# Reordering of loads, transposes, abs sums, ternarisation and pair sums across the engine queues in the conditioning phase

A Trainium2 kernel in raw Bass, reviewed for correctness before it was run.

## The reference

~~~python
import numpy as np
import jax
import jax.numpy as jnp
def _softmax(x, axis=-1):
    return jax.nn.softmax(x, axis=axis)
def _gelu(x):
    return jax.nn.gelu(x, approximate=True)
def _silu(x):
    return jax.nn.silu(x)
def _sigmoid(x):
    return jax.nn.sigmoid(x)
def _layernorm(x, axis=-1, eps=1e-05):
    m = jnp.mean(x, axis=axis, keepdims=True)
    v = jnp.var(x, axis=axis, keepdims=True)
    return (x - m) / jnp.sqrt(v + eps)
def _scatter_add(tgt, idx, src, axis=0):
    return tgt.at[idx].add(src)
def _segment_sum(src, seg, n):
    return jax.ops.segment_sum(src, seg, n)
kernel_name = 'mk_adaln_ffn_d1_seqx_r2_b1612b'
def setup_inputs(seed: int=0):
    np.random.seed(seed)
    _w = jnp.asarray
    def _rec_inputs():
        import jax
        import jax.numpy as jnp
        _rk = jax.random.key(seed)
        x = 7.22e-05 + 1 * jax.random.normal(jax.random.fold_in(_rk, 1), (2, 2048, 512), jnp.float32)
        _lenS = 2048 - jax.random.randint(jax.random.fold_in(_rk, 7), (2,), 0, max(1, 2048 // 4) + 1, jnp.int32)
        _lenS2 = 2048 - jax.random.randint(jax.random.fold_in(_rk, 8), (2,), 0, max(1, 2048 // 4) + 1, jnp.int32)
        cond_8 = jax.random.uniform(jax.random.fold_in(_rk, 11), (2, 8), jnp.float32, 0.0, 0.999837)
        return (x, cond_8)
    x, cond_8 = _rec_inputs()
    def _L0_cond_setup():
        import jax, jax.numpy as jnp
        import numpy as np
        key = jax.random.key(seed)
        k1, k2, k3, k4, k5 = jax.random.split(key, 5)
        B, N, T, O, G = (32, 128, 512, 512, 8)
        x = jax.random.normal(k1, (B, N, T), dtype=jnp.float32)
        y = jax.random.uniform(k2, (B, G), dtype=jnp.float32)
        weight = jax.random.normal(k3, (G, O, T), dtype=jnp.float32) * (1.0 / np.sqrt(T))
        mask = jax.random.uniform(k4, (O, T), dtype=jnp.float32)
        bias = jax.random.normal(k5, (O,), dtype=jnp.float32)
        return {'x': x, 'y': y, 'weight': weight, 'mask': mask, 'bias': bias}
    _L0_cond_all = _L0_cond_setup()
    _L0_cond_in = {k: v for k, v in _L0_cond_all.items() if k in ('weight', 'mask', 'bias')}
    del _L0_cond_all
    def _L0_ffn_setup():
        import jax, jax.numpy as jnp
        import numpy as np
        HIDDEN = 512
        INNER = 2048
        def _weight_quant(w):
            scale = 1.0 / jnp.clip(jnp.mean(jnp.abs(w)), 1e-05)
            wq = jnp.clip(jnp.round(w * scale), -1.0, 1.0) / scale
            return w + jax.lax.stop_gradient(wq - w)
        def _act_quant(x):
            scale = 127.0 / jnp.clip(jnp.max(jnp.abs(x), axis=-1, keepdims=True), 1e-05)
            xq = jnp.clip(jnp.round(x * scale), -128.0, 127.0) / scale
            return x + jax.lax.stop_gradient(xq - x)
        def _bitlinear(x, w):
            return jnp.einsum('bsi,oi->bso', _act_quant(x), _weight_quant(w))
        key = jax.random.key(seed)
        k0, k1, k2, k3 = jax.random.split(key, 4)
        x = jax.random.normal(k0, (4, 1024, HIDDEN), dtype=jnp.float32)
        w_gate = jax.random.normal(k1, (INNER, HIDDEN), dtype=jnp.float32) / np.sqrt(HIDDEN)
        w_up = jax.random.normal(k2, (INNER, HIDDEN), dtype=jnp.float32) / np.sqrt(HIDDEN)
        w_down = jax.random.normal(k3, (HIDDEN, INNER), dtype=jnp.float32) / np.sqrt(INNER)
        return {'x': x, 'w_gate': w_gate, 'w_up': w_up, 'w_down': w_down}
    _L0_ffn_all = _L0_ffn_setup()
    _L0_ffn_in = {k: v for k, v in _L0_ffn_all.items() if k in ('w_gate', 'w_up', 'w_down')}
    del _L0_ffn_all
    return {'x': x, 'cond_8': cond_8, 'L0_cond_weight': _L0_cond_in['weight'], 'L0_cond_mask': _L0_cond_in['mask'], 'L0_cond_bias': _L0_cond_in['bias'], 'L0_ffn_w_gate': _L0_ffn_in['w_gate'], 'L0_ffn_w_up': _L0_ffn_in['w_up'], 'L0_ffn_w_down': _L0_ffn_in['w_down']}
def reference(x, cond_8, L0_cond_weight, L0_cond_mask, L0_cond_bias, L0_ffn_w_gate, L0_ffn_w_up, L0_ffn_w_down):
    import jax
    import jax.numpy as jnp
    def _L0_cond_ref(x, y, weight, mask, bias):
        import jax, jax.numpy as jnp
        import numpy as np
        masked_w = weight * mask[None, :, :]
        w_bot = jnp.einsum('bg,got->bot', y, masked_w)
        return jnp.einsum('bnt,bot->bno', x, w_bot) + bias
    def _L0_ffn_ref(x, w_gate, w_up, w_down):
        import jax, jax.numpy as jnp
        import numpy as np
        HIDDEN = 512
        INNER = 2048
        def _weight_quant(w):
            scale = 1.0 / jnp.clip(jnp.mean(jnp.abs(w)), 1e-05)
            wq = jnp.clip(jnp.round(w * scale), -1.0, 1.0) / scale
            return w + jax.lax.stop_gradient(wq - w)
        def _act_quant(x):
            scale = 127.0 / jnp.clip(jnp.max(jnp.abs(x), axis=-1, keepdims=True), 1e-05)
            xq = jnp.clip(jnp.round(x * scale), -128.0, 127.0) / scale
            return x + jax.lax.stop_gradient(xq - x)
        def _bitlinear(x, w):
            return jnp.einsum('bsi,oi->bso', _act_quant(x), _weight_quant(w))
        gate = jax.nn.silu(_bitlinear(x, w_gate))
        up = _bitlinear(x, w_up)
        return _bitlinear(gate * up, w_down)
    x = x + _L0_ffn_ref(_L0_cond_ref(x, cond_8, L0_cond_weight, L0_cond_mask, L0_cond_bias), L0_ffn_w_gate, L0_ffn_w_up, L0_ffn_w_down)
    return x
_drawn_inputs = setup_inputs
def setup_inputs(seed=0):
    import zlib
    import numpy as np
    out = dict(_drawn_inputs(seed))
    spreads = {}
    factors = {}
    for name, (base, spread) in spreads.items():
        noise = np.random.default_rng([zlib.crc32(name.encode()), seed]).standard_normal(out[name].shape)
        drawn = base * np.exp(spread * noise) if base else spread * noise
        out[name] = jnp.asarray(drawn.astype(out[name].dtype))
    for name, factor in factors.items():
        out[name] = (out[name] * factor).astype(out[name].dtype)
    return out
~~~

## The kernel before

This version passed the check below.

Parts that the change does not touch are left out, as marked.

~~~python
from contextlib import ExitStack
import concourse.bass as bass
from concourse import mybir
F32 = mybir.dt.float32
BF16 = mybir.dt.bfloat16
F16 = mybir.dt.float16
ALU = mybir.AluOpType
ACT = mybir.ActivationFunctionType
AX = mybir.AxisListType
P = 128
BATCH, SEQ, HID, INNER, G = 2, 2048, 512, 2048, 8
TILES = BATCH * SEQ // P
HALF = TILES // BATCH
KH = HID // P
CH = INNER // 512
KI = INNER // P
PIECES = 4
T16 = P // G
BLOCKS = P // T16
EARLY = 6
FIRST = 3
XSLOTS = 8
LATE = TILES - 2
HSLOTS = 3
QSLOTS = 4
PLAIN = 8
SEEDED = 16
PAIR0 = SEEDED // 2
PAIR_END = LATE // 2
COND_C = 6
SUM_TILE = 10
SUM_PAIR = {9: 1, 12: 2}
SUM_BANK = (6, 7, 7)
ROUND = 12582912.0
QMAX = 127.0
FLOOR = 1e-5
GATE, UP, MIX = 4, 0, 6
A, B, GA, GB, LAST = 2, 3, (4, 6), (5, 7), (6, 7, UP)
GFIRST = 3
GROUPS = HALF - GFIRST
GSTEP = 2 * GFIRST
LATE_SLICES = {(0, 1): (0, 0), (0, 3): (0, 1), (1, 0): (0, 2), (1, 1): (0, 3), (1, 3): (1, 0), (2, 0): (1, 1),
               (2, 1): (1, 2), (2, 2): (1, 3)}
PAIRS = HALF - 1
NB = HID // 2
def cond_bank(t):
    if PLAIN <= t < SEEDED:
        return (t - PLAIN) % 6
    return t % 8 if t < PLAIN or t >= LATE else 2 * ((t // 2 - 7) % 3) + t % 2
def tiles_read(t):
    return t + 1 if t < PLAIN else PLAIN + t - LATE + 1
def pair_banks(r):
    return cond_bank(2 * r), cond_bank(2 * r + 1)
KB = KI // 2
QBUF = 4
LOOP = range(2, 7)
def build(nc, xT, x, y_col, wcond, mask, bias, w_gate, w_up, w_down, out):
    with ExitStack() as ctx:
        def sb(name, shape, dt):
            return ctx.enter_context(nc.sbuf_tensor(name, shape, dt))
        def sem(name):
            return ctx.enter_context(nc.semaphore(name))
        tern_gate = sb("tern_gate", [P, CH, KH, 512], F16)
        tern_up = sb("tern_up", [P, CH, KH, 512], F16)
        tern_down = sb("tern_down", [P, KI, HID], F16)
        mask_sb = tern_down[:, :, :].rearrange("p a n -> p (a n)").bitcast(F32).rearrange("p (b k n) -> p b k n", b=BATCH, k=KH)
        w_bot = sb("w_bot", [P, BATCH, KH, HID], F32)
        qT = sb("qT", [P, TILES, KH, P], F16)
        xT_sb = sb("xT_sb", [P, XSLOTS, KH, P], F32)
        wc = sb("wc", [P, KH, BLOCKS, HID], F32)
        raw_a = wc[:, 0:2].rearrange("p k g n -> p (k g n)").rearrange("p (a n) -> p a n", a=PIECES)
        raw_b = wc[:, 2:4].rearrange("p k g n -> p (k g n)").rearrange("p (a n) -> p a n", a=PIECES)
        low = wc[:, 0:2].rearrange("p k g n -> p (k g n)")
        combo = low[:, 0:4096].bitcast(F16).rearrange("p (i k n) -> p i k n", i=4, k=KB)
# ... lines 75 to 99 left out
        ones = sb("ones", [P, P], F32)
        abs_sum = sb("abs_sum", [P, 3, PIECES], F32)
        w_mean = sb("w_mean", [P, 4], F32)
        w_inv = sb("w_inv", [P, 4], F32)
# ... lines 104 to 120 left out
        ps = ctx.enter_context(nc.psum_tensor("ps", [P, 8, 512], F32))
# ... lines 122 to 124 left out
        s_wc = [[sem(f"s_wc{k}_{i}") for i in range(4)] for k in range(KH)]
        s_raw = [[sem(f"s_raw{m}_{a}") for a in range(PIECES)] for m in range(3)]
        s_xT = [sem(f"s_xT{i}") for i in range(XSLOTS)]
        s_qT = [sem(f"s_qT{i}") for i in range(QSLOTS)]
# ... lines 129 to 146 left out
        clipped = sem("clipped")
        tern_done = sem("tern_done")
        cond_psum = sem("cond_psum")
        h_ready = sem("h_ready")
# ... lines 151 to 203 left out
        abs_out = [tern_gate[:, :].rearrange("p c k n -> p c (k n)").bitcast(BF16),
                   tern_up[:, :].rearrange("p c k n -> p c (k n)").bitcast(BF16),
                   tern_down[:, :].rearrange("p (a k) n -> p a (k n)", a=PIECES).bitcast(BF16)]
        terns = [tern_gate[:, :].rearrange("p c k n -> p c (k n)"), tern_up[:, :].rearrange("p c k n -> p c (k n)"),
                 tern_down[:, :].rearrange("p (a k) n -> p a (k n)", a=PIECES)]
        def pair_shared(r):
            return cond_shared_sb[:, r % 2]
        block = ctx.enter_context(nc.Block())
        @block.sync
        def _(sp):
            def load_xT(t):
                if t >= XSLOTS:
                    sp.wait_ge(cond_psum, t - XSLOTS + 1)
                sp.dma_start(xT_sb[:, t % XSLOTS], xT[t]).then_inc(s_xT[t % XSLOTS], 16)
            def load_mask(b, k):
                sp.dma_start(mask_sb[:, b, k], mask[b, :, k]).then_inc(s_mask[b][k], 16)
            def load_wc(k):
                for i in range(4 if k > 0 else 0):
                    sp.dma_start(wc[:, k, 2 * i:2 * i + 2], wcond[k, :, 2 * i:2 * i + 2]).then_inc(s_wc[k][i], 16)
                load_mask(0, k)
            def load_raw(m, src, a):
                sp.dma_start(raws[m][:, a], src[a]).then_inc(s_raw[m][a], 16)
            def transpose_q(t):
                sp.wait_ge(q_ready, t + 1)
                sp.dma_start_transpose(qT[:, t], q_sb[:, t % QSLOTS]).then_inc(s_qT[t % QSLOTS], 16)
            sp.dma_start(y_sb[:, :], y_col).then_inc(s_small, 16)
            load_wc(0)
            for t in range(FIRST):
                load_xT(t)
            load_wc(1)
            for t in range(FIRST, EARLY):
                load_xT(t)
            load_wc(2)
            load_wc(3)
            for t in range(EARLY, XSLOTS):
                load_xT(t)
            sp.dma_start(bias_sb[:, :], bias.partition_broadcast(P)).then_inc(s_bias, 16)
            for a in range(PIECES):
                if a % 2 == 0:
                    sp.wait_ge(mix_psum, 2 * (a // 2 + 1))
                load_raw(0, w_gate, a)
            for t in range(8, 12):
                load_xT(t)
            transpose_q(0)
            for k in range(KH):
                load_mask(1, k)
            transpose_q(1)
            sp.wait_ge(mix_psum, 2 * KH)
            load_raw(1, w_up, 0)
            load_raw(1, w_up, 1)
            transpose_q(2)
            load_xT(12)
            load_xT(13)
            transpose_q(3)
            load_raw(1, w_up, 2)
            load_raw(1, w_up, 3)
            load_xT(14)
            for t in range(4, 8):
                transpose_q(t)
                load_xT(11 + t)
            load_xT(19)
            for a in range(2):
                sp.wait_ge(tern_done, a + 1)
                load_raw(2, w_down, a)
            for r in range(PLAIN // 2, PAIR_END):
                for t in (2 * r, 2 * r + 1):
                    transpose_q(t)
                for t in (2 * r + 10, 2 * r + 11):
                    if PAIR0 <= r + 1 and t < TILES:
                        load_xT(t)
                if r < 6:
                    sp.wait_ge(tern_done, r - 1)
                    load_raw(2, w_down, r - 2)
                    load_xT(2 * r + 12)
                    load_xT(2 * r + 13)
            for t in range(2):
                sp.dma_start(x_res[:, t], x[t]).then_inc(s_xres[t], 16)
            def transpose_q2(t):
                if t >= QBUF:
                    sp.wait_ge(down_psum, 7 * ((t - QBUF) // 2 + 1))
                for half in range(2):
                    sp.wait_ge(q2_ready[half], t + 1)
                    sp.dma_start_transpose(q2T[:, t % QBUF, KB * half:KB * half + KB, :],
                                           q2[:, 1024 * half:1024 * half + 1024]).then_inc(s_q2T[half], 16)
            def store(t):
                par = t % 2
                sp.wait_ge(result_ready, t + 1)
                sp.dma_start(out[t], result[:, par]).then_inc(s_store[par], 16)
                if t + 2 < LATE:
                    sp.dma_start(x_res[:, par], x[t + 2]).then_inc(s_xres[par], 16)
            for s in range(1, TILES):
                if s % 2 == 1 and s >= 5:
                    store(s - 5)
                    if s == TILES - 1:
                        transpose_q2(s - 1)
                    store(s - 4)
                if s < TILES - 1:
                    transpose_q2(s - 1)
                if s in (2, 3):
                    transpose_q(LATE + s - 2)
                if s == 4:
                    for q in range(QSLOTS):
                        sp.wait_ge(s_qT[q], 16 * (TILES // QSLOTS))
                    for i in range(2):
                        sp.dma_start(x_tail[:, i], x[LATE + i]).then_inc(s_xtail, 16)
            transpose_q2(TILES - 1)
            for t in (LATE - 2, LATE - 1):
                store(t)
            sp.wait_ge(last_ready, 1)
            sp.dma_start(out[LATE], h_sb[:, 0]).then_inc(s_last, 16)
            for half in range(2):
                cut = slice(NB * half, NB * half + NB)
                sp.wait_ge(last_ready, 2 + half)
                sp.dma_start(out[LATE + 1][:, cut], h_sb[:, 1, cut]).then_inc(s_last, 16)
            for par in range(2):
                sp.wait_ge(s_store[par], 16 * PAIRS)
            sp.wait_ge(s_last, 48)
        @block.gpsimd
        def _(pool):
# ... lines 323 to 327 left out
            def combine_gate(q):
                b11, b12 = tern_gate[:, q, 0:2], tern_gate[:, q + 2, 0:2]
                b21, b22 = tern_gate[:, q, 2:4], tern_gate[:, q + 2, 2:4]
                combos, done = gcombo[q], gcombo_ready[q]
                pool.wait_ge(tern_done, PIECES)
                pool.wait_ge(cond_psum, TILES if q == 0 else LATE)
                nc.gpsimd.tensor_tensor(combos[:, 0], b12, b11, ALU.subtract).then_inc(done, 1)
# ... lines 335 to 341 left out
                b21, b22 = w_bot[:, 1, 2:4, 0:NB], w_bot[:, 1, 2:4, NB:HID]
                pool.wait_ge(w_bot1_ready, KH)
                nc.gpsimd.tensor_tensor(cond_t[:, 0], b12, b11, ALU.subtract).then_inc(cond_t_ready, 1)
                nc.gpsimd.tensor_tensor(cond_t[:, 2], b22, b12, ALU.subtract).then_inc(cond_t_ready, 1)
                pool.wait_ge(cond_t_ready, 1)
                nc.gpsimd.tensor_tensor(cond_t[:, 1], b22, cond_t[:, 0], ALU.subtract).then_inc(cond_t_ready, 1)
                pool.wait_ge(cond_t_ready, 3)
                nc.gpsimd.tensor_tensor(cond_t[:, 3], b21, cond_t[:, 1], ALU.subtract).then_inc(cond_t_ready, 1)
            def apply_mask(k):
                pool.wait_ge(half_merged, 2 * k + 2)
                pool.wait_ge(s_mask[1][k], 16)
                nc.gpsimd.tensor_tensor(w_bot[:, 1, k], w_bot[:, 1, k], mask_sb[:, 1, k], ALU.mult).then_inc(w_bot1_ready, 1)
            def scale_piece(m, a):
                pool.wait_ge(mean_step, 3 * (m + 1))
                nc.gpsimd.tensor_scalar(raws[m][:, a], raws[m][:, a], w_inv[:, m:m + 1], ROUND, ALU.mult, ALU.add
                                        ).then_inc(scaled, 1)
            def pair_sum(r, i):
                s0, s1, n, sums = 2 * r % XSLOTS, 2 * r % XSLOTS + 1, r - PAIR0, x_sum[r % 2]
                a11, a12, a21, a22 = xT_sb[:, s0, 0:2], xT_sb[:, s0, 2:4], xT_sb[:, s1, 0:2], xT_sb[:, s1, 2:4]
                if i == 0:
                    for slot in (s0, s1):
                        pool.wait_ge(s_xT[slot], 16 * (2 * r // XSLOTS + 1))
                if n >= 2:
                    freed, count = ((cond_shared, n - 1), (cond_u2, n - 1), (cond_u3, n - 1), (cond_psum, 2 * r - 2))[i]
                    pool.wait_ge(freed, count)
                if i in (1, 3):
                    pool.wait_ge(x_sum_ready, 4 * n + (0, 1, 0, 2)[i])
                in0, in1, op = ((a21, a22, ALU.add), (sums[:, 0], a11, ALU.subtract), (a11, a21, ALU.subtract),
                                (a12, sums[:, 1], ALU.subtract))[i]
                nc.gpsimd.tensor_tensor(sums[:, i], in0, in1, op).then_inc(x_sum_ready, 1)
            def first_sums(r):
                pair_sum(r, 0)
                pair_sum(r, 1)
            def last_sums(r):
                pair_sum(r, 2)
                pair_sum(r, 3)
            scale_piece(0, 0)
            for k in range(KH):
                apply_mask(k)
            for a in range(1, PIECES):
                scale_piece(0, a)
            combine_cond()
            first_sums(8)
            last_sums(8)
            first_sums(9)
            scale_piece(1, 0)
            last_sums(9)
            scale_piece(1, 1)
            first_sums(10)
            scale_piece(1, 2)
            last_sums(10)
            scale_piece(1, 3)
            for r in range(11, 14):
                first_sums(r)
                last_sums(r)
            scale_piece(2, 0)
            first_sums(14)
            scale_piece(2, 1)
            last_sums(14)
            scale_piece(2, 2)
            scale_piece(2, 3)
            b11, b12 = tern_down[:, 0:KB, 0:NB], tern_down[:, 0:KB, NB:HID]
            b21, b22 = tern_down[:, KB:KI, 0:NB], tern_down[:, KB:KI, NB:HID]
            pool.wait_ge(tern_done, 3 * PIECES)
            nc.gpsimd.tensor_tensor(combo[:, 0], b12, b11, ALU.subtract).then_inc(combo_ready, 1)
            nc.gpsimd.tensor_tensor(combo[:, 2], b22, b12, ALU.subtract).then_inc(combo_ready, 1)
            def unit_of(t):
                pool.wait_ge(p_col, 3 * t + 1)
                nc.gpsimd.tensor_scalar(out_unit[:, t:t + 1], p_max[:, t % 2:t % 2 + 1], up_step[:, t:t + 1], w_mean[:, 2:3],
                                        ALU.mult, ALU.mult).then_inc(unit_done, 1)
            def finish_first(j):
                pool.wait_ge(c11_out, j + 1)
                pool.wait_ge(c12_out, j + 1)
                pool.wait_ge(s_xres[0], 16 * j + 16)
                nc.gpsimd.tensor_tensor(result[:, 0], result[:, 0], x_res[:, 0], ALU.add).then_inc(result_ready, 1)
            def scale_c22(j):
                pool.wait_ge(c22_done, j + 1)
                nc.gpsimd.tensor_scalar(result[:, 1, NB:HID], result[:, 1, NB:HID], out_unit[:, 2 * j + 1:2 * j + 2], 1.0,
                                        ALU.mult, ALU.mult).then_inc(c22_scaled, 1)
            def finish_second(j):
                pool.wait_ge(c21_out, j + 1)
                pool.wait_ge(c22_scaled, j + 1)
                pool.wait_ge(s_xres[1], 16 * j + 16)
                nc.gpsimd.tensor_tensor(result[:, 1], result[:, 1], x_res[:, 1], ALU.add).then_inc(result_ready, 1)
            def add_tiles(g, i):
                t0, t1, b = GSTEP + 2 * g, GSTEP + 2 * g + 1, g % 2
                a11, a12, a21, a22 = qT[:, t0, 0:2], qT[:, t0, 2:4], qT[:, t1, 0:2], qT[:, t1, 2:4]
                if i == 0:
                    if g == 0:
                        pool.wait_ge(cond_psum, TILES)
                        for q in range(QSLOTS):
# ... lines 433 to 468 left out
        def _(act):
            def abs_sum_piece(m, a):
                act.wait_ge(s_raw[m][a], 16)
                if m == 2 and a == 0:
# ... lines 473 to 488 left out
            def seed_tile(t):
# ... lines 490 to 494 left out
                nc.scalar.activation(ps[:, cond_bank(t)], bias_sb[:, :], ACT.Copy).then_inc(tile_seeded, 1)
            def seed_bias(r):
                act.wait_ge(h_rounded, 2 * r - 5)
                nc.scalar.activation(ps[:, pair_banks(r)[1], 0:NB], bias_sb[:, 0:NB], ACT.Copy).then_inc(cond_seeded, 1)
            def copy_first(r):
                b0, b1 = pair_banks(r)
                act.wait_ge(cond_first, r - PAIR0 + 1)
                act.wait_ge(h_rounded, 2 * r - 4)
                nc.scalar.activation(ps[:, b0, 0:NB], ps[:, b1, 0:NB], ACT.Copy).then_inc(cond_copied, 1)
            def pair_round(r, i):
# ... lines 505 to 507 left out
                nc.scalar.activation(h_sb[:, t % HSLOTS], ps[:, pair_banks(r)[i]], ACT.Copy, bias=ROUND, scale=h_inv[:, c:c + 1]
                                     ).then_inc(h_rounded, 1)
            def pair_convert(r):
                act.wait_ge(h_rounded, 2 * r + 2)
                cond_convert(2 * r)
# ... lines 513 to 629 left out
            def even_step(s):
# ... lines 631 to 636 left out
                    silu_chunk(s, 0)
                    silu_chunk(s, 1)
                if s > 0:
                    round_tile(s - 1, 1)
                if j is not None:
                    scale_c11(j)
                if g is not None:
                    convert(s - 2, 0, 1)
                    for q in range(2):
                        silu_block(g, q, 1)
                else:
                    silu_chunk(s, 2)
                if s == 0:
                    pair_round(PAIR_END - 1, 1)
                    pair_round(PAIR_END - 1, 0)
                    pair_convert(PAIR_END - 1)
                if s > 0:
                    convert(s - 1, 1, 0)
                if j is not None:
                    scale_c12(j)
                if s > 0:
                    convert(s - 1, 1, 1)
                if g is None:
                    silu_chunk(s, 3)
                if s == 2:
                    cond_round(LATE)
            for i in range(4):
                nc.scalar.dma_start(wc[:, 0, 2 * i:2 * i + 2], wcond[0, :, 2 * i:2 * i + 2]).then_inc(s_wc[0][i], 16)
            act.wait_ge(s_small, 16)
            nc.scalar.activation(warm[:, :], y_sb[:, 0:1], ACT.Silu)
            act.wait_ge(half_ready, 1)
            for k in range(KH):
                act.wait_ge(mix_psum, 2 * k + 1)
                for b in range(BATCH):
                    nc.scalar.activation(w_bot[:, b, k], ps[:, MIX], ACT.Copy, scale=half_on[:, b:b + 1]
                                         ).then_inc(half_copied, 1)
            def pair_tile(r):
                pair_round(r, 1)
                pair_round(r, 0)
                pair_convert(r)
            abs_sum_piece(0, 0)
            cond_round(0)
            seed_tile(8)
            seed_tile(9)
            abs_sum_piece(0, 1)
            cond_round(1)
            abs_sum_piece(0, 2)
            seed_tile(10)
            cond_round(2)
            abs_sum_piece(0, 3)
            cond_round(3)
            seed_tile(11)
            seed_tile(12)
            cond_round(4)
            cond_round(5)
            seed_tile(13)
            cond_round(6)
            abs_sum_piece(1, 0)
            cond_round(7)
            pair_tile(4)
            seed_tile(14)
            seed_tile(15)
            abs_sum_piece(1, 1)
            abs_sum_piece(1, 2)
            pair_tile(5)
            seed_bias(8)
            abs_sum_piece(1, 3)
            pair_tile(6)
            seed_bias(9)
            copy_first(8)
            for r in range(PAIR0 + 1, PAIR_END):
                copy_first(r)
                pair_round(r - 2, 1)
                if r + 1 < PAIR_END:
                    seed_bias(r + 1)
                pair_round(r - 2, 0)
                pair_convert(r - 2)
                if r in (9, 10, 11):
                    abs_sum_piece(2, r - 9)
                if r == 11:
                    abs_sum_piece(2, 3)
            pair_round(PAIR_END - 2, 1)
            pair_round(PAIR_END - 2, 0)
            pair_convert(PAIR_END - 2)
            for s in range(0, TILES, 2):
                even_step(s)
                odd_step(s + 1)
            scale_c11(PAIRS - 1)
            for half in range(2):
                convert(TILES - 1, 1, half)
            scale_c12(PAIRS - 1)
            scale_c21(PAIRS - 1)
        @block.vector
        def _(dve):
            def mix_weights():
                dve.wait_ge(ident_ready, 1)
                nc.vector.tensor_reduce(fold[:, :], ident[:, :].rearrange("p (g m) -> p m g", m=T16), AX.X, ALU.add
                                        ).then_inc(fold_ready, 1)
                nc.vector.tensor_reduce(half_on[:, :], ident[:, :].rearrange("p (c h m) -> p h c m", h=2, m=T16), AX.XY,
                                        ALU.add).then_inc(half_ready, 1)
                dve.wait_ge(s_small, 16)
                dve.wait_ge(fold_ready, 1)
                for i, b in enumerate((0, 1, 0)):
                    nc.vector.tensor_scalar(mix_w[:, T16 * i:T16 * i + T16], fold[:, :], y_sb[:, b:b + 1], None, ALU.mult
                                            ).then_inc(mix_w_ready, 1)
                dve.wait_ge(half_ready, 1)
            def merge_halves(k):
                for b in range(BATCH):
                    dve.wait_ge(mix_psum, 2 * k + 2)
                    dve.wait_ge(half_copied, 2 * k + b + 1)
                    nc.vector.scalar_tensor_tensor(out=w_bot[:, b, k], in0=ps[:, MIX + 1], scalar=half_on[:, 1 - b:2 - b],
                                                   in1=w_bot[:, b, k], op0=ALU.mult, op1=ALU.add).then_inc(half_merged, 1)
                    if b == 0:
                        apply_mask(k)
            def apply_mask(k):
                dve.wait_ge(half_merged, 2 * k + 1)
                dve.wait_ge(s_mask[0][k], 16)
                nc.vector.tensor_tensor(w_bot[:, 0, k], w_bot[:, 0, k], mask_sb[:, 0, k], ALU.mult).then_inc(w_bot0_ready, 1)
            def weight_mean(m):
                dve.wait_ge(abs_all_done, m + 1)
                nc.vector.tensor_reduce(w_mean[:, 3:4], ps[:, SUM_BANK[m], 0:PIECES], AX.X, ALU.add).then_inc(mean_step, 1)
                dve.wait_ge(mean_step, 3 * m + 1)
                nc.vector.tensor_scalar(w_mean[:, m:m + 1], w_mean[:, 3:4], 1.0 / (HID * INNER), FLOOR, ALU.mult, ALU.max
# ... lines 760 to 762 left out
            def ternary_piece(m, a):
                n = PIECES * m + a
                dve.wait_ge(scaled, n + 1)
                nc.vector.tensor_scalar(terns[m][:, a], raws[m][:, a], -ROUND, 1.0, ALU.add, ALU.min).then_inc(clipped, 1)
                dve.wait_ge(clipped, n + 1)
                nc.vector.tensor_scalar(terns[m][:, a], terns[m][:, a], -1.0, None, ALU.max).then_inc(tern_done, 1)
            def cond_tile(t):
                slot = t % HSLOTS
# ... lines 771 to 782 left out
            def bias_difference():
                dve.wait_ge(s_bias, 16)
                nc.vector.tensor_tensor(bias_diff[:, :], bias_sb[:, NB:HID], bias_sb[:, 0:NB], ALU.subtract
                                        ).then_inc(bias_diff_ready, 1)
            def pair_share(r):
                dve.wait_ge(bias_diff_ready, 1)
                dve.wait_ge(cond_shared, r - PAIR0 + 1)
                nc.vector.tensor_tensor(pair_shared(r), ps[:, COND_C, 0:NB], bias_diff[:, :], ALU.add
                                        ).then_inc(cond_shared_out, 1)
            def pair_seed(r):
                b0, b1 = pair_banks(r)
                dve.wait_ge(cond_u2, r - PAIR0 + 1)
                dve.wait_ge(cond_shared_out, r - PAIR0 + 1)
                nc.vector.tensor_tensor(ps[:, b0, NB:HID], ps[:, b1, 0:NB], pair_shared(r), ALU.add).then_inc(cond_summed, 1)
            def pair_c22(r):
                b1 = pair_banks(r)[1]
                dve.wait_ge(cond_u3, r - PAIR0 + 1)
                dve.wait_ge(cond_shared_out, r - PAIR0 + 1)
                nc.vector.tensor_tensor(ps[:, b1, NB:HID], ps[:, b1, 0:NB], pair_shared(r), ALU.add).then_inc(cond_c22, 1)
            def pair_largest(r):
                b0, c = pair_banks(r)[0], 4 + 2 * (r % 2)
                dve.wait_ge(cond_psum, 2 * r + 2)
# ... lines 805 to 918 left out
                if j is not None and par == 0:
                    add_blocks(j, 2, b0, b1)
                product(s, par, 2, g)
                if isinstance(s, int) and s == 0:
                    ternary_piece(2, 3)
                if isinstance(s, int) and s == 2:
                    combine_down(3, 2)
                largest(s, par, 0, 0, 3)
                product(s, par, 3, g)
                if j is not None and par == 0:
                    sum_c22(j)
                largest(s, par, 1, 3, 4)
                if not (isinstance(s, int) and s < 2):
                    dve.wait_ge(unit_done, s - 1)
                dve.wait_ge(part_ready, 2 * s + 2)
                nc.vector.tensor_scalar(p_max[:, par:par + 1], p_part[:, par, 0:1], p_part[:, par, 1:2], column(p_floor, s),
                                        ALU.max, ALU.max).then_inc(p_col, 1)
                dve.wait_ge(p_col, 3 * s + 1)
                nc.vector.reciprocal(p_inv[:, par:par + 1], p_max[:, par:par + 1]).then_inc(p_col, 1)
                dve.wait_ge(p_col, 3 * s + 2)
                nc.vector.tensor_scalar(p_scale[:, par:par + 1], p_inv[:, par:par + 1], QMAX, None, ALU.mult
                                        ).then_inc(p_col, 1)
            def round_last():
                dve.wait_ge(p_col, 3 * TILES)
                for half in range(2):
                    cut = prod[:, 1, 1024 * half:1024 * half + 1024]
                    nc.vector.tensor_scalar(cut, cut, p_scale[:, 1:2], ROUND, ALU.mult, ALU.add).then_inc(last_rounded, 1)
            mix_weights()
            for k in range(KH):
                merge_halves(k)
            dve.wait_ge(s_bias, 16)
            bias_difference()
            for t in range(PLAIN):
                cond_tile(t)
                if t == 6:
                    weight_mean(0)
            ternary_piece(0, 0)
            pair_largest(4)
            ternary_piece(0, 1)
            pair_largest(5)
            ternary_piece(0, 2)
            pair_largest(6)
            ternary_piece(0, 3)
            pair_share(8)
            for r in range(PAIR0 + 1, PAIR_END):
                pair_seed(r - 1)
                pair_largest(r - 2)
                pair_share(r)
                pair_c22(r - 1)
                if r == 9:
                    weight_mean(1)
                    units(0)
                if 10 <= r < 10 + PIECES:
                    ternary_piece(1, r - 10)
                if r == 12:
                    weight_mean(2)
                if r == 14:
                    ternary_piece(2, 0)
            pair_seed(PAIR_END - 1)
            pair_largest(PAIR_END - 2)
            pair_c22(PAIR_END - 1)
            ternary_piece(2, 1)
            pair_largest(PAIR_END - 1)
            step(0, 0)
            step(1, 1)
            step(2, 0, LATE)
            step(3, 1, LATE + 1, j=0, b0=0)
            units(1)
            dve.wait_ge(units_ready, 8)
            for s in range(4, 4 * LOOP[0]):
                step(s, s % 2, j=(s - 4 + s % 2) // 2, b0=(s - 4 + s % 2) % QBUF,
                     g=(s - GSTEP) // 2 if s >= GSTEP else None)
            with dve.Fori(LOOP[0], LOOP[-1] + 1, 1) as u:
                step(4 * u, 0, j=2 * u - 2, b0=0, g=2 * u - GFIRST)
                step(4 * u + 1, 1, j=2 * u - 1, b0=2, g=2 * u - GFIRST)
                step(4 * u + 2, 0, j=2 * u - 1, b0=2, g=2 * u + 1 - GFIRST)
                step(4 * u + 3, 1, j=2 * u, b0=0, g=2 * u + 1 - GFIRST)
            for s in range(4 * LOOP[-1] + 4, TILES):
                step(s, s % 2, j=(s - 4 + s % 2) // 2, b0=(s - 4 + s % 2) % QBUF, g=(s - GSTEP) // 2)
            round_last()
            sum_seed(PAIRS - 1)
            add_blocks(PAIRS - 1, 2, (LATE - 2) % QBUF, (LATE - 1) % QBUF)
            sum_c22(PAIRS - 1)
            finish_last(0)
            for c in range(2):
                finish_last(1, c)
        @block.tensor
        def _(pe):
            def cond_products(t, ks):
                seeded = PLAIN <= t < SEEDED
                for k in ks:
                    ins = nc.tensor.matmul(ps[:, cond_bank(t)], xT_sb[:, t % XSLOTS, k], w_bot[:, t // HALF, k],
# ... lines 1011 to 1135 left out
            early_products(KH - 1, range(FIRST, EARLY))
            def abs_total(m):
                if m == 0:
                    pe.wait_ge(ones_ready, 1)
                pe.wait_ge(h_ready, (7, 8, 8)[m])
                pe.wait_ge(abs_done, PIECES * (m + 1))
                if m == 2:
                    pe.wait_ge(mean_step, 4)
                nc.tensor.matmul(ps[:, SUM_BANK[m], 0:PIECES], ones[:, :], abs_sum[:, m], start=True, stop=True
                                 ).then_inc(abs_all_done, 1)
            def pair_product(r, i):
                b, n, (b0, b1) = 2 * r // HALF, r - PAIR0, pair_banks(r)
                s0, s1, sums, combos = 2 * r % XSLOTS, 2 * r % XSLOTS + 1, x_sum[r % 2], cond_t
                if i == 0:
# ... lines 1150 to 1170 left out
                w = w_bot[:, b]
                place = (ps[:, COND_C, 0:NB], ps[:, b1, 0:NB], ps[:, b0, 0:NB], ps[:, b1, 0:NB], ps[:, b1, 0:NB],
                         ps[:, b0, NB:HID], ps[:, b1, 0:NB])[i]
                for k in range(2):
                    tile, weight = ((sums[:, 0, k], combos[:, 0, k]), (xT_sb[:, s0, k], w[:, k, 0:NB]),
                                    (xT_sb[:, s0, 2 + k], w[:, 2 + k, 0:NB]), (sums[:, 1, k], combos[:, 1, k]),
                                    (sums[:, 2, k], combos[:, 2, k]), (sums[:, 3, k], w[:, 2 + k, NB:HID]),
                                    (xT_sb[:, s1, 2 + k], combos[:, 3, k]))[i]
                    ins = nc.tensor.matmul(place, tile, weight, start=(i == 0 and k == 0), stop=(k == 1),
                                           skip_group_check=(i > 0))
                if i == 0:
                    ins.then_inc(cond_shared, 1)
                if i == 1:
                    ins.then_inc(cond_first, 1)
                if i == 3:
                    ins.then_inc(cond_u2, 1)
                if i == 4:
                    ins.then_inc(cond_u3, 1)
                if i == 6:
                    ins.then_inc(cond_psum, 2)
            for t in range(EARLY, SEEDED):
                if t == SUM_TILE:
                    abs_total(0)
                pe.wait_ge(s_xT[t % XSLOTS], 16 * (t // XSLOTS + 1))
                if t == MIX:
                    pe.wait_ge(half_copied, 2 * KH)
                elif t == MIX + 1:
                    pe.wait_ge(half_merged, 2 * KH)
                else:
                    pe.wait_ge(tile_seeded, t - PLAIN + 1)
                cond_products(t, range(KH))
            for r in range(PAIR0, PAIR_END):
                if r == HALF // 2:
                    pe.wait_ge(w_bot1_ready, KH)
                pair_product(r, 1)
                pair_product(r, 0)
                if r in SUM_PAIR:
                    abs_total(SUM_PAIR[r])
                if r > PAIR0:
                    pair_product(r - 1, 4)
                    pair_product(r - 1, 5)
                pair_product(r, 2)
                pair_product(r, 3)
                if r > PAIR0:
                    pair_product(r - 1, 6)
            for s in range(3):
                if s < 2:
                    pe.wait_ge(s_qT[s], 16)
                else:
                    for q in range(QSLOTS):
                        pe.wait_ge(s_qT[q], 16 * ((LATE - 1 - q) // QSLOTS + 1))
                if s == 0:
                    pe.wait_ge(tern_done, PIECES)
                    pe.wait_ge(h_rounded, LATE - 4)
                    gate_chunk(0, 0)
                    pair_product(PAIR_END - 1, 4)
                    pair_product(PAIR_END - 1, 5)
                    gate_chunk(0, 1)
                    pair_product(PAIR_END - 1, 6)
                    pe.wait_ge(h_rounded, LATE - 2)
                for c in range(CH):
                    if s == 0:
                        pe.wait_ge(tern_done, PIECES + c + 1)
                    if s > 0 or c >= 2:
                        gate_chunk(s, c)
                    up_chunk(s, c)
                    if (s, c) in LATE_SLICES:
                        i, k = LATE_SLICES[s, c]
                        t = LATE + i
                        if k == 0:
                            pe.wait_ge(mean_step, 7)
                            pe.wait_ge(cond_shared_out, PAIR_END - PAIR0)
                            pe.wait_ge(s_xT[t % XSLOTS], 16 * (t // XSLOTS + 1))
                        cond_products(t, [k])
            pe.wait_ge(h_rounded, LATE)
            def step(s, odd, j, b0, g, gb):
                first = isinstance(j, int) and j == 0
                for i in range(CH):
                    if isinstance(s, int) and s < GSTEP - 1:
                        chunk(s, i)
# ... lines 1251 to 1302 left out
def kernel(x, cond_8, L0_cond_weight, L0_cond_mask, L0_cond_bias, L0_ffn_w_gate, L0_ffn_w_up, L0_ffn_w_down):
# ... lines 1304 to 1314 left out
    arrays = {
# ... lines 1316 to 1320 left out
        "bias": a(np.asarray(L0_cond_bias)),
        "w_gate": a(np.asarray(L0_ffn_w_gate).reshape(CH, 512, KH, P).transpose(0, 3, 2, 1).reshape(PIECES, P, 2048)),
        "w_up": a(np.asarray(L0_ffn_w_up).reshape(CH, 512, KH, P).transpose(0, 3, 2, 1).reshape(PIECES, P, 2048)),
        "w_down": a(np.asarray(L0_ffn_w_down).reshape(HID, PIECES, 4, P).transpose(1, 3, 2, 0).reshape(PIECES, P, 2048)),
    }
    nc = bacc.Bacc("TRN2", target_bir_lowering=False, num_devices=1)
    aps = {n: nc.dram_tensor(n, v.shape, mybir.dt.from_np(v.dtype), kind="ExternalInput").ap() for n, v in arrays.items()}
    out = nc.dram_tensor("out", (TILES, P, HID), F32, kind="ExternalOutput").ap()
# ... lines 1329 to 1332 left out
~~~

## The change

The change re-interleaves the conditioning phase so that each in-order queue meets its work closer to when the inputs are ready. The sync queue fetches xT tiles 12 to 19 around the early transposes and spreads the four w_down pieces over pairs 4 to 7. GpSimd applies the batch-1 masks first and mixes the scale pieces with the pair sums. ScalarE separates the pair rounds from their conversions, VectorE takes the row maxima ahead of the gate ternarisation, and the w_down total moves later on TensorE. The arithmetic and the semaphore protocol stay as they were.

~~~diff
--- before.py
+++ after.py
@@ -28,9 +28,8 @@
 PAIR0 = SEEDED // 2
 PAIR_END = LATE // 2
 COND_C = 6
 SUM_TILE = 10
-SUM_PAIR = {9: 1, 12: 2}
 SUM_BANK = (6, 7, 7)
 ROUND = 12582912.0
 QMAX = 127.0
 FLOOR = 1e-5
@@ -244,39 +243,40 @@
                 load_raw(0, w_gate, a)
             for t in range(8, 12):
                 load_xT(t)
             transpose_q(0)
+            transpose_q(1)
             for k in range(KH):
                 load_mask(1, k)
-            transpose_q(1)
+            transpose_q(2)
+            transpose_q(3)
+            for t in range(12, 16):
+                load_xT(t)
+            transpose_q(4)
+            transpose_q(5)
             sp.wait_ge(mix_psum, 2 * KH)
             load_raw(1, w_up, 0)
             load_raw(1, w_up, 1)
-            transpose_q(2)
-            load_xT(12)
-            load_xT(13)
-            transpose_q(3)
+            transpose_q(6)
+            transpose_q(7)
+            load_xT(16)
+            load_xT(17)
             load_raw(1, w_up, 2)
+            load_xT(18)
+            load_xT(19)
             load_raw(1, w_up, 3)
-            load_xT(14)
-            for t in range(4, 8):
-                transpose_q(t)
-                load_xT(11 + t)
-            load_xT(19)
-            for a in range(2):
-                sp.wait_ge(tern_done, a + 1)
-                load_raw(2, w_down, a)
             for r in range(PLAIN // 2, PAIR_END):
                 for t in (2 * r, 2 * r + 1):
                     transpose_q(t)
-                for t in (2 * r + 10, 2 * r + 11):
-                    if PAIR0 <= r + 1 and t < TILES:
-                        load_xT(t)
-                if r < 6:
-                    sp.wait_ge(tern_done, r - 1)
-                    load_raw(2, w_down, r - 2)
-                    load_xT(2 * r + 12)
-                    load_xT(2 * r + 13)
+                if r in (4, 5, 7):
+                    load_xT(2 * (r + 6 - r // 7))
+                    load_xT(2 * (r + 6 - r // 7) + 1)
+                if r < 8:
+                    sp.wait_ge(tern_done, r - 3)
+                    load_raw(2, w_down, r - 4)
+                if r in (8, 9, 10):
+                    load_xT(2 * (r + 5))
+                    load_xT(2 * (r + 5) + 1)
             for t in range(2):
                 sp.dma_start(x_res[:, t], x[t]).then_inc(s_xres[t], 16)
             def transpose_q2(t):
                 if t >= QBUF:
@@ -374,27 +374,31 @@
                 pair_sum(r, 1)
             def last_sums(r):
                 pair_sum(r, 2)
                 pair_sum(r, 3)
-            scale_piece(0, 0)
             for k in range(KH):
                 apply_mask(k)
-            for a in range(1, PIECES):
-                scale_piece(0, a)
+            scale_piece(0, 0)
             combine_cond()
+            scale_piece(0, 1)
             first_sums(8)
+            scale_piece(0, 2)
             last_sums(8)
+            scale_piece(0, 3)
             first_sums(9)
+            last_sums(9)
             scale_piece(1, 0)
-            last_sums(9)
+            first_sums(10)
             scale_piece(1, 1)
-            first_sums(10)
+            last_sums(10)
+            first_sums(11)
             scale_piece(1, 2)
-            last_sums(10)
+            last_sums(11)
             scale_piece(1, 3)
-            for r in range(11, 14):
-                first_sums(r)
-                last_sums(r)
+            first_sums(12)
+            last_sums(12)
+            first_sums(13)
+            last_sums(13)
             scale_piece(2, 0)
             first_sums(14)
             scale_piece(2, 1)
             last_sums(14)
@@ -669,12 +673,11 @@
                 act.wait_ge(mix_psum, 2 * k + 1)
                 for b in range(BATCH):
                     nc.scalar.activation(w_bot[:, b, k], ps[:, MIX], ACT.Copy, scale=half_on[:, b:b + 1]
                                          ).then_inc(half_copied, 1)
-            def pair_tile(r):
+            def pair_rounds(r):
                 pair_round(r, 1)
                 pair_round(r, 0)
-                pair_convert(r)
             abs_sum_piece(0, 0)
             cond_round(0)
             seed_tile(8)
             seed_tile(9)
@@ -690,32 +693,33 @@
             cond_round(4)
             cond_round(5)
             seed_tile(13)
             cond_round(6)
-            abs_sum_piece(1, 0)
             cond_round(7)
-            pair_tile(4)
+            pair_rounds(4)
             seed_tile(14)
             seed_tile(15)
+            pair_convert(4)
+            abs_sum_piece(1, 0)
+            pair_rounds(5)
+            seed_bias(8)
             abs_sum_piece(1, 1)
-            abs_sum_piece(1, 2)
-            pair_tile(5)
-            seed_bias(8)
-            abs_sum_piece(1, 3)
-            pair_tile(6)
+            pair_convert(5)
+            pair_rounds(6)
             seed_bias(9)
             copy_first(8)
+            abs_sum_piece(1, 2)
+            abs_sum_piece(1, 3)
+            pair_convert(6)
             for r in range(PAIR0 + 1, PAIR_END):
                 copy_first(r)
                 pair_round(r - 2, 1)
                 if r + 1 < PAIR_END:
                     seed_bias(r + 1)
                 pair_round(r - 2, 0)
+                if r < 13:
+                    abs_sum_piece(2, r - 9)
                 pair_convert(r - 2)
-                if r in (9, 10, 11):
-                    abs_sum_piece(2, r - 9)
-                if r == 11:
-                    abs_sum_piece(2, 3)
             pair_round(PAIR_END - 2, 1)
             pair_round(PAIR_END - 2, 0)
             pair_convert(PAIR_END - 2)
             for s in range(0, TILES, 2):
@@ -951,28 +955,28 @@
             for t in range(PLAIN):
                 cond_tile(t)
                 if t == 6:
                     weight_mean(0)
+            pair_largest(4)
             ternary_piece(0, 0)
-            pair_largest(4)
+            pair_largest(5)
+            pair_largest(6)
             ternary_piece(0, 1)
-            pair_largest(5)
             ternary_piece(0, 2)
-            pair_largest(6)
+            pair_share(8)
             ternary_piece(0, 3)
-            pair_share(8)
             for r in range(PAIR0 + 1, PAIR_END):
                 pair_seed(r - 1)
                 pair_largest(r - 2)
                 pair_share(r)
                 pair_c22(r - 1)
                 if r == 9:
                     weight_mean(1)
                     units(0)
+                if r == 13:
+                    weight_mean(2)
                 if 10 <= r < 10 + PIECES:
                     ternary_piece(1, r - 10)
-                if r == 12:
-                    weight_mean(2)
                 if r == 14:
                     ternary_piece(2, 0)
             pair_seed(PAIR_END - 1)
             pair_largest(PAIR_END - 2)
@@ -1203,15 +1207,17 @@
                 if r == HALF // 2:
                     pe.wait_ge(w_bot1_ready, KH)
                 pair_product(r, 1)
                 pair_product(r, 0)
-                if r in SUM_PAIR:
-                    abs_total(SUM_PAIR[r])
+                if r == 9:
+                    abs_total(1)
                 if r > PAIR0:
                     pair_product(r - 1, 4)
                     pair_product(r - 1, 5)
                 pair_product(r, 2)
                 pair_product(r, 3)
+                if r == 12:
+                    abs_total(2)
                 if r > PAIR0:
                     pair_product(r - 1, 6)
             for s in range(3):
                 if s < 2:
~~~

## The check

The check is the build for the chip, then a run in the instruction-level simulator with its race detector on. The run must end, and the outputs must be finite and agree with the reference within bounds. The ways it can end:

A. it passes
B. a data race: two accesses to the same memory (SBUF, PSUM or DRAM) that nothing orders, a PSUM bank conflict among them
C. a semaphore race: a wait that different increments can meet, or an increment or clear that is not ordered with a wait and can change what the wait sees
D. deadlock or hang: instructions wait on each other for ever, whether the build finds the cycle, the simulator stops, or the run times out
E. NaN or inf turns up in an output or on the way
F. wrong values: finite, but they differ from the reference by more than the check allows
G. a read of memory that was never written or still holds another tile's data, or an access out of bounds
H. the build refuses the kernel: no space, an operand or instruction that the hardware rules do not allow, or a check of the builder such as low-precision accumulation
I. the chip stops the program with an error

## The review, before the run

Only program order within the queues changes. The risks are therefore a wait cycle, a lost transitive ordering, or a load dropped or doubled.

**Coverage of loads.**
- The sync queue issues xT 0–7, 8–11, 12–15 and 16–19.
- `2 * (r + 6 - r // 7)` gives 20, 22 and 24 for r = 4, 5, 7. `2 * (r + 5)` gives 26, 28 and 30. Each tile is loaded once.
- Transposes 0–29 each appear once and in order.
- `load_raw(2, w_down, r - 4)` covers pieces 0–3, with `tern_done` waits of 1–4.

**Buffer reuse.**
- w_down piece a overwrites the gate piece in `raw_a`. `tern_done >= a + 1` follows `clipped`, so that piece has been read.
- An xT slot still waits `cond_psum >= t - 7`. For pair tiles, GpSimd's reads precede this through `x_sum_ready` and the products.
- `s_xT` and `s_qT` have one DMA in flight per slot, so no wait can be met by partial counts of two transfers (the Trainium skill's DMA page warns of this).
- `h_sb` has three slots. The ScalarE order is rounds 4, convert 4, rounds 5, convert 5, rounds 6, convert 6, then rounds 7. No round passes the previous pair's conversion.
- `mask_sb` aliases `tern_down`. w_down piece 0 needs `tern_done >= 1`, hence `scaled >= 1`. GpSimd now reaches that only after all four `apply_mask` calls, and VectorE's `tern_done` increment follows its own four, so the scratch writes from `abs_sum_piece(2, 0)` on are ordered.

**Counter order.** `scaled`, `tern_done`, `abs_done`, `x_sum_ready` and `mean_step` each have one producer engine. Each keeps its old sequence: pieces in (m, a) order, `first_sums(r)` and `last_sums(r)` before r + 1, means 0, 1, 2.

**PSUM.**
- `seed_bias(8)` needs `h_rounded >= 11` and follows `pair_rounds(5)`, which rounds tile 11 first. `copy_first(8)` needs 12.
- `seed_tile(14)` still follows `pair_rounds(4)`.
- `abs_total(2)` stays in bank 7 behind `mean_step >= 4`. The pairs use banks 0–5 and `COND_C` is bank 6, so its `start=True` clears no live group's bits (the skill's PSUM zero region is one bank).

**Wait cycles**
- `pair_largest(6)` needs `cond_psum >= 14`. Tile 13 needs `seed_tile(13)` and xT 13, and the latter needs only `q_ready >= 4` and `cond_psum >= 6`.
- `pair_share(8)` now precedes `ternary_piece(0, 3)`. Product (8,0) needs `first_sums(8)`, which sits behind `scale_piece(0, 1)` and xT 16/17. None of these needs `ternary_piece(0, 3)`.
- `abs_total(1)` needs `abs_done >= 8`. ScalarE gets there after `copy_first(8)`, which needs product (8,1), issued earlier. up pieces 2 and 3 need `cond_psum` of at most 12.
- `abs_sum_piece(2, 0..3)` now precedes conversions 7–10. The w_down pieces sit behind transposes 8/9, 10/11, 12/13 and 14/15, which need only conversions 4–7.
- `abs_total(2)` sits at r = 12 after (12,3). It needs ScalarE's trip 12 up to `abs_sum_piece(2, 3)`, so `copy_first(12)` and rounds of pair 10. `pair_largest(10)` needs `cond_psum >= 22`, reached at r = 11. Nothing there needs (11,6), which follows.
- `scale_piece(2, 0)` needs `mean_step >= 9` from VectorE trip 13. That trip needs (13,0), (12,4) and (11,6), none of which needs `first_sums(14)`.

**Least trusted place.** `pair_largest(6)` reuses pair 4's `h_inv` columns (`c = 4 + 2 * (r % 2)`), and part of its body is not shown. In the old order no transitive path tied it to `pair_round(4)`: `cond_psum >= 14` and `scaled >= 3` do not imply that round. The passing version must have held an explicit wait, and moving the call ahead of two ternary pieces keeps it.

**Numerics.** The operations and operands are the same. `SUM_PAIR` and `pair_tile` have no remaining visible use.

A 88%, B 4%, C 1%, D 4%, E 0.5%, F 1%, G 0.5%, H 1%, I 0%.

Forecast: A

## The result

The version passed the check. It also gave the right result on a Trainium2 chip.

## An earlier try

An earlier version of this change deadlocked:

~~~text
DeadlockException: Deadlock detected!
simulate(): machine quiescent with 13 timeline(s) still parked — deadlock:
  core 0 I-1197: parked on SemWait { wait: SyncWait { sync_type: semaphore, id: 193, ant_name: Some("gate_psum"), wait_mode: sem_ge_imm, wait_value: Some(3), wait_reg: None }, receive_overhead_ns: 4 }
  core 0 I-202: parked on SemWait { wait: SyncWait { sync_type: semaphore, id: 191, ant_name: Some("q_ready"), wait_mode: sem_ge_imm, wait_value: Some(29), wait_reg: None }, receive_overhead_ns: 0 }
  core 0 I-2547: parked on SemWait { wait: SyncWait { sync_type: semaphore, id: 195, ant_name: Some("silu_ready"), wait_mode: sem_ge_imm, wait_value: Some(3), wait_reg: None }, receive_overhead_ns: 11 }
  core 0 I-3762: parked on DeviceAcquire { device: Engine { engine: PE, component: WAIT_STAGE }, role: OTHER, parts: DeviceParts { mask: 65535, mode: 0 } }
  core 0 I-3762: parked on SemWait { wait: SyncWait { sync_type: semaphore, id: 144, ant_name: Some("s_xT6"), wait_mode: sem_ge_imm, wait_value: Some(64), wait_reg: None }, receive_overhead_ns: 29 }
[cut]
~~~

From that version to this one:

~~~diff
--- before.py
+++ after.py
@@ -267,19 +267,19 @@
             for r in range(PLAIN // 2, PAIR_END):
                 for t in (2 * r, 2 * r + 1):
                     transpose_q(t)
                 if r in (4, 5, 7):
                     load_xT(2 * (r + 6 - r // 7))
                     load_xT(2 * (r + 6 - r // 7) + 1)
                 if r < 8:
                     sp.wait_ge(tern_done, r - 3)
                     load_raw(2, w_down, r - 4)
-                if r in (8, 9):
+                if r in (8, 9, 10):
                     load_xT(2 * (r + 5))
                     load_xT(2 * (r + 5) + 1)
             for t in range(2):
                 sp.dma_start(x_res[:, t], x[t]).then_inc(s_xres[t], 16)
             def transpose_q2(t):
                 if t >= QBUF:
                     sp.wait_ge(down_psum, 7 * ((t - QBUF) // 2 + 1))
                 for half in range(2):
                     sp.wait_ge(q2_ready[half], t + 1)
~~~

## Which parts matter

Each of these was run through the same check:

- the change without its part at lines 32 to 250 (from `SUM_PAIR = {9: 1, 12: 2}`) of the kernel before: deadlocked ("DeadlockException: Deadlock detected! / simulate(): machine quiescent with 7 timeline(s) still parked — deadlock: /   core 0 I-1004: parked on SemWait { wait: SyncWait { sync_type: semaphore, id: 148, ant_name: Some("s_qT2"), wait_mode: sem_ge_imm, wait_value: Some(16), wait_reg: None }, receive_overhead_ns: 8 }")
- the change without its part at lines 254 to 278 (from `transpose_q(2)`) of the kernel before: failed with a data race ("RaceCondition: Single-core race (core 0) / READ(q_sb) without proper synchronization with prior op WRITE(q_sb) which is Activation instruction #37, but this READ is only synchronized with Activation instructions through #34. The current op is SDMA packets on HWDGE queue of SP (qSPDynamicHW) engines 0,1,2,3,4,5,6,7,8,9,10,11,12,13,14,15 (#50 on engine 0). / Prior Instruction I-1036 : ACT Activation wait:S[s_qT2]>=16 out=[dt.float16@q_sb_set+1024:[[2048, 128], [1, 512]]] in=[dt.float32@h_sb_set:[[1536, 128], [1, 512]], -12582912, 1, 0] func=ActivationFunct")

## Why

Only the order of work inside the in-order queues changes. The pass therefore rests on four things: each load and transpose is still issued exactly once, no signal sits on its queue behind a wait that depends on it, every wait still means the same event, and no transitive ordering between conflicting accesses is lost.

**xT loads.** The new queue loads tiles 12–15, then 16–19. `load_xT(2 * (r + 6 - r // 7))` gives pairs 20, 22 and 24 for r = 4, 5, 7. `if r in (8, 9, 10)` gives 26, 28 and 30.

The earlier try had `if r in (8, 9):` there, so nothing loaded tiles 30 and 31. Tile 30 uses slot 6 after tiles 6, 14 and 22, so TensorE's `pe.wait_ge(s_xT[t % XSLOTS], 16 * (t // XSLOTS + 1))` asks for 64. The report shows that wait parked: `s_xT6`, `wait_value: Some(64)`.

In TensorE's order the wait follows `up_chunk(0, 1)` and precedes `gate_chunk(0, 2)`. ScalarE's `silu_chunk(0, 2)` comes before `pair_convert(PAIR_END - 1)`. This fits the parked `gate_psum` wait for 3, and the `q_ready` wait for 29 that `transpose_q(28)` makes on the sync queue. The root was a missing increment; the other waits piled up behind it.

Position matters as well as presence. By the same chain, loading tile 30 after `transpose_q(28)` would make a true cycle of sync, ScalarE and TensorE. That is not run. At r = 10 the load precedes it.

**Transposes and `q_sb` slots.** The two parts of the sync queue form one permutation. Without the first part, transposes 2–5 and loads 12–15 are missing. The queue then goes from `transpose_q(1)` to `transpose_q(6)`, which waits for `q_ready` at 7. The race text shows a ScalarE conversion into slot 2 that waits for `s_qT2` at 16. With tile 2's transpose missing, the first transpose in queue order that increments `s_qT2` is tile 6's, so conversion and transpose wait on each other. The report names this wait.

Without the second part, transposes 2–5 are issued twice. The second `transpose_q(2)` waits only for `q_ready >= 3`, which was met long before. The first one has already let tile 6's conversion overwrite slot 2 (`q_sb_set+1024`, wait 16). The repeated read is ordered through ScalarE instruction #34 only, while the write is #37, so the detector reports a race. Issuing each transpose once keeps a slot's count in step with the conversions that wait on it.

**w_down.** `sp.wait_ge(tern_done, r - 3)` precedes `load_raw(2, w_down, r - 4)`, so piece a follows the ternarised gate piece a. ScalarE's `abs_sum_piece(2, r - 9)` now precedes `pair_convert(r - 2)`. Piece 3 is loaded after transposes 14 and 15, which need the conversion of pair 7 in trip 9, while ScalarE wants the piece in trip 12. `abs_total(2)` after `pair_product(12, 3)` needs nothing that follows it on TensorE.

**Bank 7.** `abs_total(2)` still waits `mean_step >= 4`, so the mean of w_up has been reduced before the bank is written again. The pair products use other banks.

**Not settled.** The bodies of `pair_largest`, `pair_round` and `abs_sum_piece` are partly left out. The pass shows that moving `pair_largest(6)` earlier caused no race on `h_inv`, but no printed line shows which wait orders it. The GpSimd, VectorE and ScalarE reorderings were not tried with one of them left out. No run shows whether the new order is faster.

## On a chip

This version also gave the right result on a Trainium2 chip, so little is left open for these inputs. Timing-dependent faults that one run need not hit stay open in principle: the Trainium skill's DMA page says that DMAs on one queue may finish their writes out of order, so the code relies on its completion semaphores, which the race detector checked.

## The review in hindsight

The forecast was right, and the step that the failing runs bear on was the enumeration on the sync queue: "Each tile is loaded once" and "Transposes 0–29 each appear once and in order". The three failing runs each break at least one of these two statements: loads 30 and 31 missing, transposes 2–5 and loads 12–15 missing, transposes 2–5 and loads 12–15 repeated.

There is one real gap. The section on wait cycles never follows tiles 30 and 31 to their reader. These are plain late tiles, read in `LATE_SLICES` on TensorE between gate chunks, and by the chain above tile 30's load must precede `transpose_q(28)` on the sync queue. The review counted that they are loaded but did not place the loads against that reader.

The place named least trusted, `pair_largest(6)` and the `h_inv` columns, was closed by inference: "The passing version must have held an explicit wait". The pass agrees with it, but no printed line confirms it. None of the failing runs was at that place.

## What to carry to other kernels

When loads or transposes are reordered by hand on an in-order queue, write out every index over all trips and check that each occurs exactly once. A missing one can leave a semaphore short and deadlock far away, and a repeated one can read a slot whose writer has already been released. For the last tiles, find the reader that sits outside the main loop and check that its count can be reached, and that the load does not sit behind a wait that depends on that reader. Treat a list such as `(8, 9, 10)` as data to be counted against the total.
